# A change to a kernel

A Trainium2 kernel in Tile. Each change is traced through the code before it is run; then its result is given, and at the end why.

## The inputs

From the reference program:

~~~python
kernel_name = 'mk_adaln_d1_jaxref_r4_555c22'
~~~

The reference program's inputs, by name, type and shape:

~~~text
L0_attn_x: float32 [4, 512, 512]
L0_attn_Wq: float32 [512, 2048]
L0_attn_bq: float32 [2048]
L0_attn_Wk: float32 [512, 2048]
L0_attn_bk: float32 [2048]
L0_attn_Wv: float32 [512, 2048]
L0_attn_bv: float32 [2048]
L0_attn_Wo: float32 [2048, 512]
L0_attn_bo: float32 [512]
L0_ffn_gate_weight: float32 [8, 512]
L0_ffn_w_gate: float32 [8, 352, 512]
L0_ffn_w_up: float32 [8, 352, 512]
L0_ffn_w_down: float32 [8, 512, 352]
L0_ffn_sw_gate: float32 [704, 512]
L0_ffn_sw_up: float32 [704, 512]
L0_ffn_sw_down: float32 [512, 704]
L0_c: float32 [4, 512]
L0_wmod: float32 [512, 3072]
~~~

## The kernel

This version passes the check below. Parts that the changes do not touch are left out, as marked.

~~~python
from contextlib import ExitStack
import concourse.bass as bass
import concourse.tile as tile
from concourse import mybir
from concourse._compat import with_exitstack
from concourse.masks import make_causal_mask, make_identity
F32 = mybir.dt.float32
AF = mybir.ActivationFunctionType
ALU = mybir.AluOpType
AX = mybir.AxisListType
PSUM = bass.MemoryType.PSUM
P = 128
B, S, D = 4, 512, 512
H, DH = 16, 128
NE, F, NSH = 8, 352, 2
NC = D // P
NTB = S // P
GH = 4
NG = H // GH
HW = S // 2
QT = S // H
FCH = [(0, 128), (128, 128), (256, 96)]
FS = NSH * F
NSC = FS // P
FT = FS - NSC * P
assert 2 * FT == P and NSC == 5
EW = 2 * NC * F + len(FCH) * D
SQ = 4 * 2 * P
FK = 3
FL = FS // 2 - 2 * P
ND = 4
SW = NSC * SQ + NC * P + 4 * FK * HW
EGU = 2 * NC * F
TOPK = 2
CAP = B * S
NT = TOPK * B * S // P + NE - 1
NA = NT - 3
NFILL = 15
NROW = NE * CAP + (NE - 1) * P
I32 = mybir.dt.int32
MASKED = -3.0e38
EPS = 1e-5
SA, CA, GA, SB, CB, GB = range(6)
# ... lines 44 to 62 left out
):
    nc = tc.nc
    qscale = DH**-0.5
    ENG = mybir.EngineType
    const = ctx.enter_context(tc.tile_pool(name="const", bufs=1))
    psum = ctx.enter_context(tc.tile_pool(name="psum", bufs=2, space=PSUM))
    small = ctx.enter_context(tc.tile_pool(name="small", bufs=4))
    work = ctx.enter_context(tc.tile_pool(name="work", bufs=2))
    banks = ExitStack()
    psum2 = banks.enter_context(tc.tile_pool(name="psum2", bufs=1, space=PSUM))
    def bank(tag, name):
        if tag in ("ps", "pt"):
            return psum.tile([P, 512], F32, tag=tag, name=name)
        bufs = {"w": 3, "po": 1}[tag]
        return psum2.tile([P, 512], F32, tag=tag, bufs=bufs, name=name)
    ident = const.tile([P, P], F32, name="ident")
    make_identity(nc, ident)
    cmask = const.tile([P, P], F32, name="cmask")
    make_causal_mask(nc, cmask, mask_val=MASKED)
    ones = const.tile([P, P], F32, name="ones")
    nc.gpsimd.memset(ones, 1.0)
    before = const.tile([P, P], F32, name="before")
    nc.gpsimd.affine_select(
        out=before,
        in_=ones,
        compare_op=ALU.is_gt,
        fill=0.0,
        base=0,
        pattern=[[1, P]],
        channel_multiplier=-1,
    )
    rank = const.tile([P, NE], F32, name="rank")
    slot0 = const.tile([P, NE], F32, name="slot0")
    full = const.tile([P, B * NTB], F32, name="full")
    ltri = const.tile([P, NE, NE], F32, name="ltri")
    tileno = const.tile([P, NT], F32, name="tileno")
# ... lines 99 to 103 left out
    for k in range(B * NTB):
        nc.gpsimd.memset(full[:, k : k + 1], float(k * P))
    for i in range(NT):
        nc.gpsimd.memset(tileno[:, i : i + 1], float(i))
    nothing = const.tile([P, P], F32, name="nothing")
    nc.gpsimd.memset(nothing, 0.0)
    dram = ctx.enter_context(tc.tile_pool(name="dram", bufs=1, space=bass.MemoryType.DRAM))
    xs = dram.tile([NROW, D], F32, name="xs")
    ys = dram.tile([NT * P, D], F32, name="ys")
    cT = const.tile([P, NC, B], F32, name="cT")
    nc.sync.dma_start(out=cT, in_=cond)
    bqT = const.tile([P, H], F32, name="bqT")
    bkT = const.tile([P, H], F32, name="bkT")
    bvT = const.tile([P, H], F32, name="bvT")
    gwT = const.tile([P, NC, NE], F32, name="gwT")
    mod = const.tile([P, 2, NC, B], F32, name="mod")
    hots = [const.tile([P, B * NTB, NE], F32, name=f"hots_{k}") for k in range(TOPK)]
    cw = [const.tile([P, B * NTB], F32, name=f"cw_{k}") for k in range(TOPK)]
    slots = [const.tile([P, B * NTB], I32, name=f"slots_{k}") for k in range(TOPK)]
    at = const.tile([P, B * NTB, NE], F32, name="at")
    seen = const.tile([P, B * NTB + 1, NE], F32, name="seen")
    nc.gpsimd.memset(seen[:, 0, :], 0.0)
    xr = dram.tile([B - 1, P, NTB * D], F32, name="xr")
    h2 = dram.tile([B, P, 4, 2, HW], F32, name="h2")
    xres = {}
    sums = {
        "wq": dram.tile([H // 2, P, 5 * 2 * DH], F32, name="sums_q"),
        "wk": dram.tile([H // 2, P, 5 * 2 * DH], F32, name="sums_k"),
        "wv": dram.tile([NG, P, 5 * 4 * DH], F32, name="sums_v"),
        "wo": dram.tile([NG, P, 2 * 6 * HW], F32, name="sums_o"),
        "ws": dram.tile([NSC, P, 7, 2, P], F32, name="sums_s"),
        "sdn": dram.tile([P, 7, FK, HW], F32, name="sums_d"),
    }
    mod_rows = dram.tile([6, B, D], F32, name="mod_rows")
    cs = small.tile([P, NC, B], F32, tag="cs", bufs=1, name="cs")
    nc.scalar.activation(cs, cT, AF.Silu)
    def load_wmod(pool, tag, sec):
        wm = pool.tile([P, NC, D], F32, tag=tag, bufs=1, name=f"wm_{sec}")
        nc.sync.dma_start(
            out=wm,
            in_=wmod[:, sec * D : (sec + 1) * D].rearrange("(c p) n -> p c n", p=P),
        )
        return wm
    def modulate(sec, wm):
        pm = bank("ps", f"pm_{sec}")[:B, :]
        for c in range(NC):
            nc.tensor.matmul(
                pm, lhsT=cs[:, c, :], rhs=wm[:, c, :], start=(c == 0), stop=(c == NC - 1)
            )
        row = work.tile([B, D], F32, tag="gy", name=f"row_{sec}")
# ... lines 154 to 157 left out
        else:
            sgn = work.tile([B, D], F32, tag="gy", name=f"sgn_{sec}")
# ... lines 160 to 165 left out
        if sec in (SA, CA):
            pt = bank("pt", f"pmt_{sec}")
            for c in range(NC):
                nc.tensor.transpose(
                    pt[:, c * B : (c + 1) * B], row[:, c * P : (c + 1) * P], ident[:B, :B]
                )
            nc.vector.tensor_copy(
                mod[:, sec].rearrange("p c b -> p (c b)"), pt[:, : NC * B]
            )
        else:
            nc.sync.dma_start(out=mod_rows[sec], in_=row)
    def spread(dst, sec, b=None):
        if b is None:
            src = mod_rows[sec].unsqueeze(0).to_broadcast([P, B, D])
        else:
            src = mod_rows[sec, b : b + 1, :].to_broadcast([P, D])
        nc.sync.dma_start(out=dst, in_=src)
    ga_bc = const.tile([P, D], F32, name="ga_bc")
# ... lines 184 to 186 left out
    def normed(b, n, fine=(1,)):
        if n == 1:
            src = xh = late["first"]
        else:
            src = xres[b]
            xh = late["x"]
            rows = late["mod"]
            for t in range(NTB):
                nc.vector.tensor_mul(src[:, t, :], src[:, t, :], ga_bc)
                nc.gpsimd.tensor_add(src[:, t, :], src[:, t, :], xh[:, t, :])
                yield
        mv = small.tile([P, NTB, 2], F32, tag="mv", name=f"mv_{n}_{b}")
        for t in range(NTB):
            st = small.tile([P, 6], F32, tag="st", name=f"st_{n}_{b}_{t}")
            nc.vector.bn_stats(st, src[:, t, :])
            nc.vector.bn_aggr(mv[:, t, :], st)
            if t in fine:
                yield
        rstd = small.tile([P, NTB], F32, tag="rstd", name=f"rstd_{n}_{b}")
        nc.vector.tensor_scalar_add(rstd, mv[:, :, 1], EPS)
        nc.scalar.activation(rstd, rstd, AF.Ln)
        nc.scalar.activation(rstd, rstd, AF.Exp, scale=-0.5)
        idle = n == 2 and b == B - 1
        if idle:
            less = small.tile([P, NTB], F32, tag="less", name=f"less_{n}_{b}")
            nc.vector.scalar_tensor_tensor(
                less, mv[:, :, 0], -1.0, rstd, op0=ALU.mult, op1=ALU.mult
            )
        yield
        for t in range(NTB):
            if not idle:
                nc.vector.tensor_scalar(
                    xh[:, t, :],
                    src[:, t, :],
                    mv[:, t, 0:1],
                    rstd[:, t : t + 1],
                    op0=ALU.subtract,
                    op1=ALU.mult,
                )
            else:
                nc.scalar.activation(
                    xh[:, t, :],
                    src[:, t, :],
                    AF.Identity,
                    bias=less[:, t : t + 1],
                    scale=rstd[:, t : t + 1],
                )
            if n == 2:
                nc.vector.tensor_mul(xh[:, t, :], xh[:, t, :], rows[0])
                nc.gpsimd.tensor_add(xh[:, t, :], xh[:, t, :], rows[1])
            if t in fine:
                yield
        late[b] = xh
    def turned_block(b, n, xh, c):
        pt = bank("pt", f"pln_{n}_{b}_{c}")
        for t in range(NTB):
            nc.tensor.transpose(
                pt[:, t * P : (t + 1) * P], xh[:, t, c * P : (c + 1) * P], ident
            )
        return pt
    def turn(b, c, xh, dst):
        pt = turned_block(b, 1, xh, c)
        kh, c2 = divmod(c, 2)
        dst = dst[:, 2 * kh : 2 * kh + 2, c2, :]
        pt = pt.rearrange("p (s w) -> p s w", s=2)
        scale, shift = mod[:, CA, c, b : b + 1], mod[:, SA, c, b : b + 1]
        if c2 == 0:
            nc.scalar.activation(dst, pt, AF.Identity, bias=shift, scale=scale)
        else:
            nc.vector.tensor_scalar(
                dst, pt, scale, shift, op0=ALU.mult, op1=ALU.add
            )
    def bc(a):
        return a.unsqueeze(2).to_broadcast([P, NTB, NE])
    def route(b, xh):
        def t8(tag):
            return small.tile([P, NTB, NE], F32, tag=tag, bufs=2, name=f"{tag}_{b}")
        def t1(tag):
            return small.tile([P, NTB], F32, tag=tag, bufs=2, name=f"{tag}_{b}")
        sc, red = t8("sc"), t1("red")
        hTs = {}
        def logits(c):
            pl = bank("w", f"prt_{b}_{c}")[:, : NTB * NE]
            for t in range(NTB):
                nc.tensor.matmul(
# ... lines 272 to 278 left out
            if c == 0:
                nc.vector.tensor_copy(sc, pl)
            else:
                nc.vector.tensor_add(sc, sc, pl)
        for c in range(NC):
            pt = turned_block(b, 2, xh, c)
            hTs[c] = work.tile([P, S], F32, tag="gy", name=f"hT_{b}_{c}")
            nc.scalar.copy(hTs[c], pt)
            nc.sync.dma_start(
                out=h2[b, :, c // 2 * 2 : c // 2 * 2 + 2, c % 2, :],
# ... lines 289 to 302 left out
        def top(k):
            best, first = t1(f"m{k}"), t1(f"f{k}")
            hot = hots[k][:, blks, :]
            nc.vector.tensor_reduce(best, sc, AX.X, ALU.max)
            nc.vector.tensor_tensor(hot, sc, bc(best), ALU.is_equal)
            nc.vector.tensor_tensor(
                hot, hot, rank.unsqueeze(1).to_broadcast([P, NTB, NE]), ALU.mult
            )
            nc.vector.tensor_reduce(first, hot, AX.X, ALU.max)
            nc.vector.tensor_tensor(hot, hot, bc(first), ALU.is_equal)
            return best, hot
# ... lines 314 to 332 left out
        if b == B - 1:
            yield
        pr = bank("pt", f"prk_{b}")[:, : NTB * NE]
        nc.tensor.matmul(
            pr, lhsT=before, rhs=hit.rearrange("p t e -> p (t e)"), start=True, stop=False
# ... lines 338 to 352 left out
        for k, hot in ((0, hot1), (1, hot2)):
# ... lines 354 to 357 left out
            for t in range(NTB):
                sent = nc.gpsimd.indirect_dma_start(
# ... lines 360 to 363 left out
                    in_=xh[:, t, :],
                    in_offset=None,
                )
                tc.declare_no_dep(sent.ins, group="sent", reason="no two tokens share a slot")
                tc.add_to_no_dep_group("sent", sent.ins)
        yield
    def plan_tiles(shp):
        late["plan"] = []
        def t(tag, *dims, dt=F32):
            return shp.tile([P, *dims], dt, tag=tag, name=tag)
        def over(a, n):
            return a.unsqueeze(1).to_broadcast([P, n, a.shape[1]])
        def each(a, n):
            return a.unsqueeze(2).to_broadcast([P, a.shape[1], n])
        pn = bank("pt", "pn")[:, :NE]
        nc.tensor.matmul(pn, lhsT=ones, rhs=seen[:, B * NTB, :], start=True, stop=True)
        count = t("count", NE)
# ... lines 381 to 385 left out
        tiles = t("tiles", NE)
# ... lines 387 to 392 left out
        yield
        past = t("past", NT, NE)
        nc.vector.tensor_tensor(past, each(tileno, NE), over(ends, NT), ALU.is_ge)
        which = t("which", NT)
        nc.vector.tensor_reduce(which, past, AX.X, ALU.add)
        nc.vector.tensor_scalar_min(which, which, float(NE - 1))
        expert_of = t("expert_of", NT, dt=I32)
        nc.vector.tensor_copy(expert_of, which)
        yield
# ... lines 402 to 404 left out
        )
        nc.vector.tensor_tensor(past, past, over(step, NT), ALU.mult)
        nc.vector.tensor_reduce(which, past, AX.X, ALU.add)
        nc.vector.scalar_tensor_tensor(
            which, tileno, float(P), which, op0=ALU.mult, op1=ALU.add
        )
        row_of = t("row_of", NT, dt=I32)
        nc.vector.tensor_copy(row_of, which)
        late["plan"] = [expert_of, row_of]
        used = t("used", 1, dt=I32)
        nc.vector.tensor_copy(used, ends[:, NE - 1 :])
        late["used"] = used
        yield
        move = t("move", NE)
# ... lines 419 to 432 left out
    PROD = [(0, 0), (1, 2), (6, 3), (3, 6), (4, 1), (5, 5), (2, 4)]
    def sums_of_a(eng, w):
        eng.tensor_add(w[:, 4], w[:, 2], w[:, 3])
        eng.tensor_sub(w[:, 2], w[:, 0], w[:, 2])
        eng.tensor_sub(w[:, 5], w[:, 4], w[:, 0])
        eng.tensor_sub(w[:, 6], w[:, 1], w[:, 5])
    def sums_of_b(eng, w):
        eng.tensor_sub(w[:, 4], w[:, 3], w[:, 1])
        eng.tensor_sub(w[:, 1], w[:, 1], w[:, 0])
        eng.tensor_sub(w[:, 5], w[:, 3], w[:, 1])
        eng.tensor_sub(w[:, 6], w[:, 5], w[:, 2])
    def most_of_b(eng, w):
        eng.tensor_sub(w[:, 4], w[:, 3], w[:, 1])
        eng.tensor_add(w[:, 5], w[:, 4], w[:, 0])
        eng.tensor_sub(w[:, 6], w[:, 5], w[:, 2])
    def rest_of_b(eng, w):
        eng.tensor_sub(w[:, 1], w[:, 1], w[:, 0])
    att = left.enter_context(tc.tile_pool(name="att", bufs=2))
    wts = right.enter_context(tc.tile_pool(name="wts", bufs=2, side="right"))
    def seven(name, n, mm, take, places=None):
        def product(k):
            w = bank("w", f"w{k}_{name}")[:, :n]
            mm(k - 1, w)
            return w
        def tmp(k):
            if places:
                return places[k]
            return att.tile([P, n], F32, tag=f"{k}_{n}", bufs=1, name=f"{k}_{name}")
        p1, u2, u3 = (tmp(k) for k in ("p1", "u2", "u3"))
        p5 = tmp("p5") if "p5" in take else None
        take["p1"](p1, product(1))
        yield
# ... lines 465 to 471 left out
        if "p5" in take:
            take["p5"](p5, w5)
        take["22"](p5 if "p5" in take else w5, u3)
        u4 = None
        if "u4" in take:
            u4 = tmp("p1")
            take["u4"](u4, p5 if "p5" in take else w5, u2)
        yield
        take["21"](product(4), u3)
        yield
        take["12"](product(3), *((p5, u2) if u4 is None else (u4,)))
    sbk = const.tile([P, H], F32, name="sbk")
    dbk = const.tile([P, H // 2], F32, name="dbk")
    dbq = const.tile([P, H // 2], F32, name="dbq")
    def load_quadrants(tag, src, j, b, n=2 * DH, bufs=2):
        w = wts.tile([P, 7, 2, n // 2], F32, tag=tag, bufs=bufs, name=f"{tag}_{b}_{j}")
        flat = w.rearrange("p q c n -> p (q c n)")
        if b == 0:
            nc.sync.dma_start(out=flat[:, : 4 * n], in_=src[j])
            sums_of_a(nc.gpsimd, w)
        else:
            nc.sync.dma_start(out=flat[:, : 2 * n], in_=src[j, :, : 2 * n])
            nc.sync.dma_start(out=flat[:, 2 * n :], in_=sums[tag][j])
        return w
    def save_sums(tag, j, b, w):
        if b == 0:
            nc.sync.dma_start(
                out=sums[tag][j], in_=w[:, 2:].rearrange("p q c n -> p (q c n)")
            )
    def load_wq(b, j):
        return load_quadrants("wq", wq, j, b)
    def load_wk(b, i):
        return load_quadrants("wk", wk, i, b)
    def load_wv(b, g):
        return load_quadrants("wv", wv, g, b, n=4 * DH, bufs=1)
    def load_wo(b, g):
        w = att.tile([P, 2, 7, HW], F32, tag="wo", bufs=1, name=f"wo_{b}_{g}")
        src = wo[g].rearrange("p (h q n) -> p h q n", h=2, q=4)
        if b == 0:
            nc.sync.dma_start(out=w[:, :, :4], in_=src)
            sums_of_b(nc.gpsimd, w.rearrange("p h q n -> p q h n"))
        else:
            nc.sync.dma_start(out=w[:, :, 0], in_=src[:, :, 0])
            nc.sync.dma_start(
# ... lines 516 to 520 left out
        def mm(i, dst):
            sa, sb_ = PROD[i]
            for c in range(2):
                nc.tensor.matmul(
                    dst,
                    lhsT=w[:, sa, c, :],
                    rhs=h7[b][:, sb_, c, :],
                    start=c == 0,
                    stop=c == 1,
                )
        tokens = qT.rearrange("p (t j) -> p t j", j=H)
        def out(r, s):
            return tokens[:, s * HW : (s + 1) * HW, j + r * (H // 2)]
# ... lines 534 to 552 left out
        def mm(k, dst):
            sa, sb_ = PROD[k]
            for c in range(2):
                nc.tensor.matmul(
                    dst,
                    lhsT=w[:, sa, c, :],
                    rhs=h7[b][:, sb_, c, :],
                    start=c == 0,
                    stop=c == 1,
                )
        def out(r, s):
            return kT[:, r, s * HW : (s + 1) * HW]
        def biased(o, p, bias):
            nc.scalar.activation(o, p, AF.Identity, bias=bias, scale=qscale)
        def add(o, p, u, scale=qscale):
            nc.vector.scalar_tensor_tensor(o, p, scale, u, op0=ALU.mult, op1=ALU.add)
        def u3(o, p, u):
            biased(o, p, dbk[:, i : i + 1])
            nc.gpsimd.tensor_add(o, o, u)
# ... lines 572 to 587 left out
    def halves(a):
        return a.rearrange("p (t n) -> p t n", t=2)
    def project_v(b, g, w, v):
        def mm(k, dst):
            sa, sb_ = PROD[k]
            for t2 in range(2):
                for c in range(2):
                    nc.tensor.matmul(
                        dst[:, t2 * HW : (t2 + 1) * HW],
                        lhsT=h7[b][:, sb_, c, t2 * P : (t2 + 1) * P],
                        rhs=w[:, sa, c, :],
                        start=t2 == 0 and c == 0,
                        stop=t2 == 1 and c == 1,
                    )
        def out(r, s):
            return v[:, 2 * s : 2 * s + 2, r * HW : (r + 1) * HW]
# ... lines 604 to 622 left out
        def mm(k, dst):
            sa, sb_ = PROD[k]
            for t2 in range(2):
                for hp in range(2):
                    nc.tensor.matmul(
                        dst[:, t2 * HW : (t2 + 1) * HW],
                        lhsT=oSs[hp][:, sa, t2 * P : (t2 + 1) * P],
                        rhs=w[:, hp, sb_, :],
                        start=t2 == 0 and hp == 0,
                        stop=t2 == 1 and hp == 1,
                    )
        def into(r, s):
            return xres[b][:, 2 * r : 2 * r + 2, s * HW : (s + 1) * HW]
        def add(eng, r, s, *terms):
            for t in terms:
                eng.tensor_add(into(r, s), into(r, s), halves(t))
        def last(p, p5, u2):
            add(nc.vector, 0, 1, p)
            add(nc.gpsimd, 0, 1, p5, u2)
        def less(p, u3):
            nc.vector.tensor_sub(into(1, 0), into(1, 0), halves(p))
            add(nc.gpsimd, 1, 0, u3)
        def first(p, p1):
            add(nc.vector, 0, 0, p)
            add(nc.gpsimd, 0, 0, p1)
# ... lines 648 to 662 left out
    QO = [i * (i + 1) // 2 * P for i in range(NTB)]
    KO = [0, 512, 896, 1152]
    def scores(name, u, h, qT, kT, prob):
        rsum = small.tile([P, NTB], F32, tag="rsum", name=f"rsum_{name}")
        for i in range(NTB):
            n = (i + 1) * P
            ps = bank("ps", f"ps_{name}_{i}")
            q0 = h * S + i * P
            nc.tensor.matmul(
# ... lines 672 to 678 left out
            nmax = small.tile([P, 1], F32, tag="nmax", name=f"nmax_{name}_{i}")
# ... lines 680 to 689 left out
    def attend(name, u, h, prob, v, oS):
        probT = att.tile([P, 10 * P], F32, tag="probT", bufs=1, name=f"probT_{name}")
        for js in ((0,), (1,), (2, 3)):
            pt = bank("pt", f"ppt_{name}_{js[0]}")
            at = 0
            for j in js:
                for i in range(j, NTB):
                    nc.tensor.transpose(
                        pt[:, at : at + P],
                        prob[:, QO[i] + j * P : QO[i] + (j + 1) * P],
                        ident,
# ... lines 701 to 703 left out
            if js[0] != 1:
                nc.vector.tensor_copy(dst, pt[:, :at])
            else:
                nc.scalar.copy(dst, pt[:, :at])
            yield
        po = bank("po", f"po_{name}")
        for j in range(NTB):
            nc.tensor.matmul(
# ... lines 712 to 725 left out
    h7, late = {}, {}
    def load_first(b):
        late["first"] = work.tile([P, NTB, D], F32, tag="xh", bufs=1, name=f"xh_1_{b}")
        nc.sync.dma_start(
            out=late["first"], in_=x[b].rearrange("(t p) d -> p t d", p=P)
        )
    def open_out(b):
        xres[b] = work.tile([P, NTB, D], F32, tag="xres", bufs=1, name=f"xres_{b}")
        nc.sync.dma_start(
            out=xres[b], in_=bo.unsqueeze(1).to_broadcast([P, NTB, D])
        )
    def load_for_second(b):
        late["x"] = work.tile([P, NTB, D], F32, tag="xh", bufs=1, name=f"xh_2_{b}")
        nc.sync.dma_start(out=late["x"], in_=x[b].rearrange("(t p) d -> p t d", p=P))
        spread(ga_bc, GA, b)
        late["mod"] = [
            work.tile([P, D], F32, tag=f"rows{k}", bufs=1, name=f"rows{k}_{b}")
            for k in range(2)
        ]
        spread(late["mod"][0], CB, b)
        spread(late["mod"][1], SB, b)
# ... lines 747 to 754 left out
    def quadrants(b):
        h7[b] = att.tile([P, 7, 2, HW], F32, tag="h7", bufs=1, name=f"h7_{b}")
        for c in range(NC):
            turn(b, c, late["first"], h7[b])
            if c == NC - 1:
                sums_of_b(nc.vector, h7[b])
            else:
                yield
    NGB = B * NG
    kTs, vs, oSs, wos, qTs = {}, {}, {}, {}, {}
    def next_k(G, q):
        b, g = divmod(G, NG)
        kTs[G, q] = att.tile(
            [P, 2, S], F32, tag=f"kT{q}", bufs=2 - q, name=f"kT_{b}_{g}_{q}"
        )
        i = 2 * G + q
        w = wk_t.pop(0)
        save_sums("wk", i, b, w)
        yield from project_k(b, 2 * g + q, w, kTs[G, q])
        if i + 2 < 2 * NGB:
            wk_t.append(load_wk(*divmod(i + 2, H // 2)))
    def next_q(b, j):
        if j == 0:
            qTs[b] = att.tile([P, H * S], F32, tag="qT", bufs=1, name=f"qT_{b}")
        w = wq_t.pop(0)
        save_sums("wq", j, b, w)
        yield from project_q(b, j, w, qTs[b])
        i = b * (H // 2) + j + 2
        if i < B * (H // 2):
            wq_t.append(load_wq(*divmod(i, H // 2)))
    def queries(b):
        return in_order(*(next_q(b, j) for j in range(H // 2)))
    def next_v(G):
        b, g = divmod(G, NG)
        vs[G] = att.tile([P, NTB, GH * DH], F32, tag="v", bufs=1, name=f"v_{G}")
        w = wv_t.pop(0)
        save_sums("wv", g, b, w)
        yield from project_v(b, g, w, vs[G])
        if G + 1 < NGB:
            wv_t.append(load_wv(*divmod(G + 1, NG)))
    def next_o(G):
        b, g = divmod(G, NG)
        w = wos.pop(G)
        if b == 0:
            nc.sync.dma_start(
                out=sums["wo"][g].rearrange("p (h q) -> p h q", h=2),
                in_=w[:, :, 1:].rearrange("p h q n -> p h (q n)"),
            )
        yield from project_out(b, g, oSs.pop(G), w)
        if (G + 1) % NG:
            wos[G + 1] = load_wo(*divmod(G + 1, NG))
    def first_half(G, u, prob):
        b, g = divmod(G, NG)
        yield from scores(f"{G}_{u}", u, g * GH + u, qTs[b], kTs[G, u // 2], prob)
    def second_half(G, u, prob):
        if u % 2 == 0:
            oSs.setdefault(G, []).append(
                att.tile([P, 7, HW], F32, tag="oS", bufs=3, name=f"oS_{G}_{u}")
            )
        h = G % NG * GH + u
        yield from attend(f"{G}_{u}", u, h, prob, lambda: vs[G], oSs[G][-1])
    def second_norm(b):
        yield from normed(b, 2)
        nc.sync.dma_start(out=xr[b], in_=xres[b].rearrange("p t d -> p (t d)"))
        yield
        yield from route(b, late[b])
    def shared_sums():
        n = HW // ND
        for k in range(NSC):
            w = wts.tile([P, 7, 2, P], F32, tag="wq", name=f"ws_sums_{k}")
# ... lines 825 to 831 left out
        for k in range(ND):
            w = wts.tile([P, 7 * 2 * P], F32, tag="wq", name=f"sdn_sums_{k}")
# ... lines 834 to 843 left out
    def by_turns(*gens):
        gens = list(gens)
        while gens:
            for gen in list(gens):
                if next(gen, gens) is gens:
                    gens.remove(gen)
                yield
    def in_order(*gens):
        for gen in gens:
            while next(gen, gens) is not gens:
                yield
            yield
    def steps(gen, n):
        for k in range(n):
            next(gen)
            if k + 1 < n:
                yield
    def weave(main, n, fill, count):
        done = 0
        for k in range(n):
            next(main, None)
            while done * n < count * (k + 1):
                done += 1
                next(fill, None)
    def weave_at(main, plan, fill, side=None, spots=()):
        for k, n in enumerate(plan):
            next(main)
            for _ in range(n):
                next(fill)
            if k in spots:
                next(side)
        assert next(main, main) is main
    def drain(gen):
        for _ in gen:
            pass
    SEVEN = 7
    def rest_of_modulation():
        secs = (GA, SB, CB, GB)
        wm = load_wmod(work, "xh", secs[0])
        for k, sec in enumerate(secs):
            yield
            yield
            modulate(sec, wm)
            if k + 1 < len(secs):
                wm = load_wmod(work, "xh", secs[k + 1])
    PLANS = [
# ... lines 890 to 894 left out
    FIRST = [
# ... lines 896 to 900 left out
    OPENING = [
# ... lines 902 to 906 left out
    LAST = PLANS[:3] + [(0,) * 8]
    with tc.manual_schedule(engines={ENG.PE, ENG.DVE, ENG.Activation, ENG.SP}):
# ... lines 909 to 917 left out
        drain(next_k(0, 0))
        fill = by_turns(next_v(0), rest_of_modulation())
        weave(queries(0), 8 * SEVEN, fill, 18)
        drain(fill)
        pending, prepare = None, shared_sums()
        for G in range(NGB):
            b, g = divmod(G, NG)
            if G == 0:
                plans, fill = FIRST, in_order(next_k(G, 1), next_k(G + 1, 0))
            elif g == 0:
                plans = OPENING
                fill = in_order(next_o(G - 1), next_k(G, 1), next_k(G + 1, 0))
            elif G == NGB - 1:
                plans, fill = LAST, in_order(next_k(G, 1), next_v(G), next_o(G - 1))
            else:
                plans = PLANS
                fill = in_order(
                    next_k(G, 1), next_v(G), next_o(G - 1), next_k(G + 1, 0)
                )
            for u in range(GH):
                prob = att.tile([P, 10 * P], F32, tag="prob", name=f"prob_{G}_{u}")
                parts = [first_half(G, u, prob)]
                if pending is not None:
                    parts.append(second_half(*pending))
                pending = (G, u, prob)
# ... lines 943 to 954 left out
                elif g == 3 and u == 2 and b + 1 < B:
                    side = in_order(quadrants(b + 1))
                    spots = (0, 1, 3, 5)
                main = by_turns(*parts)
                next(parts[0])
                weave_at(main, plans[u], fill, side if spots else None, spots)
                if (G, u) == (NGB - 1, 1):
                    right.close()
                    shp = right.enter_context(
                        tc.tile_pool(name="shared", bufs=1, side="right")
                    )
                    ws = [
                        shp.tile([P, 7, 2, P], F32, tag=f"ws{k}", name=f"ws{k}")
                        for k in range(NSC)
                    ]
                    wst = shp.tile([P, NC, P], F32, name="wst")
# ... lines 971 to 976 left out
                if g == 3 and u == 3 and b + 1 < B:
                    long = in_order(second_half(*pending), next_v(G + 1))
                    weave(queries(b + 1), 8 * SEVEN, long, 4 + SEVEN)
                    pending = None
                if b == B - 1 and g < 3:
                    next(prepare, None)
                if b + 1 < B:
                    if (g, u) == (2, 0):
                        load_first(b + 1)
                if (g, u) == (0, 1):
                    wos[G] = load_wo(b, 0)
                if (g, u) == (0, 2 if b > 0 else 1):
                    open_out(b)
                if (g, u) == (3, 2):
                    load_for_second(b)
                if G == 1 and u == 0:
                    nc.sync.dma_start(
                        out=ys[NA * P :, :].rearrange("(p n) (c w) -> p (n c) w", p=P, w=P),
                        in_=nothing.unsqueeze(1).to_broadcast([P, (NT - NA) * NC, P]),
                    )
                k, n = GH * G + u - 1, NROW // P // NFILL
                if 0 <= k < NFILL:
                    nc.sync.dma_start(
                        out=xs[k * n * P : (k + 1) * n * P, :].rearrange(
                            "(p n) (c w) -> p (n c) w", p=P, w=P
                        ),
                        in_=nothing.unsqueeze(1).to_broadcast([P, n * NC, P]),
                    )
        drain(second_half(*pending))
        drain(next_o(NGB - 1))
    left.close()
    moe = left.enter_context(tc.tile_pool(name="moe", bufs=2, reuse_waits="tile"))
    gb_bc = moe.tile([P, B, D], F32, tag="gb_bc", bufs=1, name="gb_bc")
    sdn = moe.tile([P, 7, FK, HW], F32, tag="sdn", bufs=1, name="sdn")
    half = B // 2
    h2s, hids = {}, {}
    phase = []
    wdn = [moe.tile([P, EW - EGU], F32, tag=f"wdn{j}", bufs=1, name=f"wdn{j}") for j in range(2)]
    for b in range(half):
        h2s[b] = moe.tile([P, 7, 2, HW], F32, tag="h2", name=f"h2s_{b}")
    wgu = [moe.tile([P, EGU], F32, tag=f"wgu{j}", bufs=1, name=f"wgu{j}") for j in range(2)]
    def load_h2(b):
        if b not in h2s:
            h2s[b] = moe.tile([P, 7, 2, HW], F32, tag="h2", name=f"h2s_{b}")
        nc.sync.dma_start(
            out=h2s[b][:, :4].rearrange("p q c n -> p (q c n)"),
            in_=h2[b].rearrange("p q c n -> p (q c n)"),
        )
    def flat_of(a):
        return a.rearrange("p q c n -> p (q c n)")
    gate = wgu[1][:, : 2 * S].rearrange("p (b n) -> p b n", b=2)
    up = wgu[0][:, 3 * S : 5 * S].rearrange("p (b n) -> p b n", b=2)
    AT = {0: (0, 0), 1: (1, 0), 2: None, 3: (0, 2), 4: (1, 2)}
    def open_hidden(b):
        hids[b] = phase[-1].tile([P, 2, 4, FK, HW], F32, tag="hid", bufs=1, name=f"hid_{b}")
        nc.gpsimd.memset(hids[b][FL:, :, :, 1, :], 0.0)
    def halves2(a):
        return a.rearrange("p b (s n) -> p b s n", s=2)
    def shared_tail(b):
        pt = bank("w", f"pst_{b}")
        for c in range(NC):
            nc.tensor.matmul(
                pt,
                lhsT=wst[:, c, :],
                rhs=h2s[b][:, c // 2 * 2 : c // 2 * 2 + 2, c % 2, :],
                start=(c == 0),
                stop=(c == NC - 1),
            )
        sg = gate[:, b % 2]
        nc.scalar.activation(sg[FT:, :], pt[:FT, :], AF.Silu)
        for k in range(2):
            rows = slice(FT + k * FT // 2, FT + (k + 1) * FT // 2)
            nc.vector.tensor_mul(
                hids[b // 2 * 2][FT:FL, b % 2, k::2, 1, :],
                halves(sg[rows]),
                halves(pt[rows]),
            )
    def shared_hidden(b, k):
        def mm(i, dst):
            sa, sb_ = PROD[i]
            for n in range(2):
                for c in range(2):
                    nc.tensor.matmul(
                        dst[:, n * HW : (n + 1) * HW],
                        lhsT=ws[k][:, sa, c, :],
                        rhs=h2s[b + n][:, sb_, c, :],
                        start=(n == 0 and c == 0),
                        stop=(n == 1 and c == 1),
                    )
        def out(a, s):
            return a[:, :, s * HW : (s + 1) * HW]
        def first(p, p1):
            nc.vector.tensor_add(out(gate, 0), halves(p), halves(p1))
            nc.scalar.activation(out(gate, 0), out(gate, 0), AF.Silu)
        def last(p, u4):
            nc.vector.tensor_add(out(gate, 1), halves(p), halves(u4))
            nc.scalar.activation(out(gate, 1), out(gate, 1), AF.Silu)
        yield from seven(
            f"s_{b}_{k}",
            S,
            mm,
            {
                "p1": lambda o, p: nc.scalar.copy(o, p),
                "u2": lambda o, p, u: nc.vector.tensor_add(o, p, u),
                "11": first,
                "u3": lambda o, p, u: nc.vector.tensor_add(o, p, u),
                "22": lambda p, u3: nc.vector.tensor_add(out(up, 1), halves(p), halves(u3)),
                "u4": lambda o, p, u2: nc.vector.tensor_add(o, p, u2),
                "21": lambda p, u3: nc.vector.tensor_sub(out(up, 0), halves(u3), halves(p)),
                "12": last,
            },
            {key: wgu[0][:, n * S : (n + 1) * S] for n, key in enumerate(("p1", "u2", "u3"))},
        )
    def keep_hidden(b, k):
        hid, g, u = hids[b], halves2(gate), halves2(up)
        if AT[k] is not None:
            kh, kc = AT[k]
            nc.vector.tensor_mul(hid[:, :, kh::2, kc, :], g, u)
            return
        for kh in range(2):
            rows = slice(kh * FT, (kh + 1) * FT)
            nc.vector.tensor_mul(hid[:FT, :, kh::2, 1, :], g[rows], u[rows])
    def hidden_slots(b, n):
        if n == 1:
            place = flat_of(h2s[b + 1])
            places = [place[:, q * FK * HW : (q + 1) * FK * HW] for q in range(3)]
        else:
            x1, x2 = wdn if b == 0 else [flat_of(w) for w in ws[:2]]
            places = [x1[:, : FK * HW], x1[:, FK * HW : 2 * FK * HW], x2[:, : FK * HW]]
        return [hids[b][:, n, q] for q in range(4)] + [
            q.rearrange("p (c n) -> p c n", c=FK) for q in places
        ]
    def hidden_sums(slots7, cs):
        a11, a12, a21, a22, s4, s5, s6 = (a[:, cs] for a in slots7)
        nc.vector.tensor_add(s4, a21, a22)
        yield
        nc.vector.tensor_sub(s5, s4, a11)
        yield
        nc.vector.tensor_sub(a21, a11, a21)
        yield
        nc.vector.tensor_sub(s6, a12, s5)
        yield
    def shared_down(b, n, slots7):
        bn = b + n
        def mm(i, dst):
            sa, sb_ = PROD[i]
            for t2 in range(2):
                for c in range(FK):
                    rows = FL if c == 1 else P
                    nc.tensor.matmul(
                        dst[:, t2 * HW : (t2 + 1) * HW],
                        lhsT=slots7[sa][:rows, c, t2 * P : (t2 + 1) * P],
                        rhs=sdn[:rows, sb_, c, :],
                        start=(t2 == 0 and c == 0),
                        stop=(t2 == 1 and c == FK - 1),
                    )
        def gb(s):
            return gb_bc[:, bn, s * HW : (s + 1) * HW].unsqueeze(1).to_broadcast([P, 2, HW])
        def sy():
            return halves(work.tile([P, D], F32, tag="gy", name=f"sy_{bn}"))
        def into(r, s):
            return xres[bn][:, 2 * r : 2 * r + 2, s * HW : (s + 1) * HW]
        def add(r, s, *terms, sub=None):
            if b >= half:
                if sub is not None:
                    nc.vector.tensor_sub(into(r, s), into(r, s), halves(sub))
                for a in terms:
# ... lines 1144 to 1152 left out
            y = sy()
            if sub is not None:
                nc.vector.tensor_sub(y, halves(terms[0]), halves(sub))
            else:
                nc.vector.tensor_add(y, halves(terms[0]), halves(terms[1]))
            nc.vector.tensor_mul(y, y, gb(s))
            nc.vector.tensor_add(into(r, s), into(r, s), y)
        def u4(o, p, u2):
            nc.vector.tensor_add(o, p, u2)
            if b >= half:
                nc.vector.tensor_add(into(0, 1), into(0, 1), halves(o))
        def last(p, u4):
            add(0, 1, p, *(() if b >= half else (u4,)))
        places = {
            key: flat_of(h2s[b])[:, q * S : (q + 1) * S] for q, key in enumerate(("p1", "u2", "u3"))
# ... lines 1168 to 1193 left out
                yield
        keep_hidden(b, NSC - 1)
        drain(hidden_sums(slots7, slice(2, 3)))
        more = hidden_slots(b, 1)
        sums7 = hidden_sums(more, slice(0, 3))
        for n, _ in enumerate(in_order(shared_down(b, 0, slots7))):
            if 1 < n < 6:
                next(sums7)
            yield
        yield from in_order(shared_down(b, 1, more))
    NSEV = NSC * SEVEN
    expert = {}
    def other(i):
        if i < 2 or i >= NA:
            return {}
        return dict(
            cond=expert[i] != expert[i - 2]
        )
    def load_in(i):
        expert[i] = e = nc.sync.value_load(
            late["plan"][0][0:1, i : i + 1], min_val=0, max_val=NE - 1
        )
        nc.sync.dma_start(
            out=wgu[i % 2],
            in_=wexp[bass.ds(e, 1), :, :EGU].rearrange("o p w -> p (o w)"),
            **other(i),
        )
    def load_rows(i):
        r = nc.sync.value_load(late["plan"][1][0:1, i : i + 1], min_val=0, max_val=NROW - P)
        if "xt" not in late:
            late["xt"] = moe.tile([P, NTB, D], F32, tag="xr1", bufs=1, name="xt")
        xt = late["xt"][:, i % 3, :]
        nc.sync.dma_start(out=xt, in_=xs[bass.ds(r, P), :])
        return xt
    def load_down(i):
        e = expert[i]
        nc.sync.dma_start(
            out=wdn[i % 2],
            in_=wexp[bass.ds(e, 1), :, EGU:].rearrange("o p w -> p (o w)"),
            **other(i),
        )
    def tile_in(i, xt):
        pt = bank("pt", f"pxt_{i}")
        for c in range(NC):
            nc.tensor.transpose(
                pt[:, c * P : (c + 1) * P], xt[:, c * P : (c + 1) * P], ident
            )
        xT = phase[-1].tile([P, NC, P], F32, tag="xT", name=f"xT_{i}")
        nc.vector.tensor_copy(xT.rearrange("p c s -> p (c s)"), pt)
        return xT
    def tile_hidden(i, xT):
        pg = bank("w", f"pgt_{i}")
        pu = bank("ps", f"put_{i}")
        for k, ps in enumerate((pg, pu)):
            for c in range(NC):
                at = (k * NC + c) * F
                nc.tensor.matmul(
                    ps[:, :F],
                    lhsT=xT[:, c, :],
                    rhs=wgu[i % 2][:, at : at + F],
                    start=(c == 0),
                    stop=(c == NC - 1),
                )
        sg = phase[-1].tile([P, F], F32, tag="tsg", name=f"tsg_{i}")
        nc.scalar.activation(sg, pg[:, :F], AF.Silu)
        ht = phase[-1].tile([P, F], F32, tag="ht", name=f"ht_{i}")
        nc.vector.tensor_mul(ht, sg, pu[:, :F])
        return ht
    def tile_turn(i, ht):
        pt = bank("pt", f"pht_{i}")
        for k, (f0, fn) in enumerate(FCH):
            nc.tensor.transpose(pt[:fn, k * P : (k + 1) * P], ht[:, f0 : f0 + fn], ident)
        hT_t = phase[-1].tile([P, len(FCH), P], F32, tag="hTt", name=f"hTt_{i}")
        nc.vector.tensor_copy(
            hT_t[:, 0:2, :].rearrange("p k s -> p (k s)"), pt[:, : 2 * P]
        )
        nc.scalar.copy(hT_t[:96, 2, :], pt[:96, 2 * P : 3 * P])
        return hT_t
    def tile_down(i, hT_t):
        py = bank("po", f"pyt_{i}")
        for k, (_, fn) in enumerate(FCH):
            nc.tensor.matmul(
                py,
                lhsT=hT_t[:fn, k, :],
                rhs=wdn[i % 2][:fn, k * D : (k + 1) * D],
                start=(k == 0),
                stop=(k == len(FCH) - 1),
            )
        yt = phase[-1].tile([P, D], F32, tag="yt", name=f"yt_{i}")
        nc.scalar.copy(yt, py)
        return yt
    def keep(i, yt):
        nc.sync.dma_start(out=ys[i * P : (i + 1) * P, :], in_=yt)
    def finish(bt):
        b, t = divmod(bt, NTB)
        nc.sync.dma_start(out=out[b, t * P : (t + 1) * P, :], in_=xres[b][:, t, :])
    y_sb = {}
    def fetch(n, bt):
        if n % 2 == 0:
            place = wdn[n // 2 % 2][:, : TOPK * D]
        else:
            if "y" not in late:
                late["y"] = work.tile([P, 2, TOPK * D], F32, tag="xh", bufs=1, name="y_sb")
            place = late["y"][:, n // 2 % 2, :]
        y_sb[n] = place.rearrange("p (k d) -> p k d", k=TOPK)
        for k in range(TOPK):
            nc.gpsimd.indirect_dma_start(
                out=y_sb[n][:, k, :],
                out_offset=None,
                in_=ys,
                in_offset=bass.IndirectOffsetOnAxis(ap=late["plan"][2][k][:, bt : bt + 1], axis=0),
            )
    def combine(n, bt):
        b, t = divmod(bt, NTB)
        x_t, (y1, y2) = xres[b][:, t, :], (y_sb[n][:, k, :] for k in range(TOPK))
        w1, w2 = (cw[k][:, bt : bt + 1] for k in range(TOPK))
        if b >= half:
            nc.vector.scalar_tensor_tensor(x_t, y1, w1, x_t, op0=ALU.mult, op1=ALU.add)
            yield
            nc.vector.scalar_tensor_tensor(x_t, y2, w2, x_t, op0=ALU.mult, op1=ALU.add)
            return
        nc.scalar.mul(y1, y1, w1)
        yield
        nc.vector.scalar_tensor_tensor(y2, y2, w2, y1, op0=ALU.mult, op1=ALU.add)
        nc.vector.tensor_mul(y2, y2, gb_bc[:, b, :])
        nc.gpsimd.tensor_add(x_t, x_t, y2)
        finish(bt)
    def divided():
        load_xr(2, moe, "xr0")
        rgb = phase[-1].tile([P, 2, D], F32, tag="rgb", bufs=1, name="rgb")
        for n in range(2):
            for c in range(NC):
                cols = slice(c * P, (c + 1) * P)
                nc.vector.reciprocal(rgb[:, n, cols], gb_bc[:, half + n, cols])
                yield
        for b in range(half, B):
            for t in range(NTB):
                nc.gpsimd.tensor_mul(xres[b][:, t, :], xres[b][:, t, :], rgb[:, b - half, :])
                yield
    with tc.manual_schedule(engines={ENG.PE, ENG.DVE, ENG.Activation, ENG.SP}):
        load_h2(0)
        load_h2(1)
        nc.sync.dma_start(out=sdn, in_=sums["sdn"])
        spread(gb_bc, GB)
        def load_xr(b, pool, tag):
            xres[b] = pool.tile([P, NTB, D], F32, tag=tag, bufs=1, name=f"xr_{b}")
            nc.sync.dma_start(out=xres[b].rearrange("p t d -> p (t d)"), in_=xr[b])
        def open_phase(name):
            while phase:
                phase.pop()
                parts.close()
            phase.append(parts.enter_context(tc.tile_pool(name=name, bufs=2)))
        parts = ExitStack()
        open_phase("half1")
        load_xr(0, moe, "xr0")
        open_hidden(0)
        shared_tail(0)
        sums_of_b(nc.gpsimd, h2s[0])
        shared_tail(1)
        sums_of_b(nc.vector, h2s[1])
        def slots_found():
            yield from in_order(normed(B - 1, 2, (0, 1, 2)))
            for _ in range(4):
                yield
            yield from in_order(route(B - 1, late[B - 1]))
            late["steps"] = plan_tiles(shp)
            for _ in range(4):
                next(late["steps"])
                yield
            next(late["steps"])
            yield
        main, fill = shared(0), slots_found()
        for _ in range(NSEV):
            next(main)
            next(fill, None)
        drain(fill)
        load_xr(1, work, "xh")
        next(main)
        load_in(0)
        load_in(1)
        for _ in range(SEVEN - 1):
            next(main)
        load_down(0)
        load_down(1)
        xts = {0: load_rows(0), 1: load_rows(1)}
        drain(main)
        for b in range(half):
            nc.sync.dma_start(out=xr[b], in_=xres[b].rearrange("p t d -> p (t d)"))
        open_phase("tiles")
        turned = {0: tile_in(0, xts.pop(0))}
        flat, ready = {}, divided()
        for i in range(NA + 1):
            if i < NA:
                ht = tile_hidden(i, turned.pop(i))
                if i + 2 < NA:
                    load_in(i + 2)
                    xts[i + 2] = load_rows(i + 2)
                if i + 1 < NA:
                    turned[i + 1] = tile_in(i + 1, xts.pop(i + 1))
            if i >= 1:
                yt = tile_down(i - 1, flat.pop(i - 1))
                if i + 1 < NA:
                    load_down(i + 1)
                keep(i - 1, yt)
            if i < NA:
                flat[i] = tile_turn(i, ht)
            next(late["steps"], None)
            if i == 4:
                load_h2(2)
                load_h2(3)
            if i >= 6:
                next(ready, None)
            if i == 8:
                most_of_b(nc.gpsimd, h2s[2])
                most_of_b(nc.gpsimd, h2s[3])
        used = nc.values_load(
            late["used"][0:1, 0:1],
            min_val=0,
            max_val=NT,
        )
        with tc.If(used > NA):
            for i in range(NA, NT):
                load_in(i)
                xt = load_rows(i)
                load_down(i)
                ht = tile_hidden(i, tile_in(i, xt))
                keep(i, tile_down(i, tile_turn(i, ht)))
        open_phase("half2")
        order = [bt for b in (0, 2, 3, 1) for bt in range(b * NTB, (b + 1) * NTB)]
        open_hidden(2)
        load_xr(0, moe, "xr1")
        shared_tail(2)
        shared_tail(3)
        rest_of_b(nc.gpsimd, h2s[2])
        rest_of_b(nc.gpsimd, h2s[3])
        for m in range(4):
            fetch(m, order[m])
        def combined():
            for m, bt in enumerate(order):
                if m == 3 * NTB:
                    load_xr(1, moe, "xr1")
                yield from combine(m, bt)
                if m + 4 < len(order):
                    fetch(m + 4, order[m + 4])
                yield
        main, fill = shared(2), combined()
        weave(main, 4, iter(()), 0)
        weave(main, NSEV - 6, fill, 6 * NTB)
        weave(main, 5, iter(()), 0)
        weave(main, 2 * SEVEN - 2, fill, 2 * NTB)
        drain(main)
        drain(fill)
        parts.close()
    banks.close()
    left.close()
    right.close()
def kernel(**inputs):
    import numpy as np
    import concourse.bacc as bacc
    from concourse.bass_utils import run_bass_kernel_spmd
    a = {k.removeprefix("L0_"): np.asarray(v) for k, v in inputs.items()}
    def per_head(v):
        return v.reshape(H, DH).T
    def by_chunk(w):
        e, k, n = w.shape
        c = -(-k // P)
        full = np.zeros((e, c * P, n), w.dtype)
        full[:, :k] = w
        return full.reshape(e, c, P, n).transpose(0, 2, 1, 3).reshape(e, P, c * n)
    def chunked(w):
        return w.T.reshape(NC, P, w.shape[0]).transpose(1, 0, 2)
    def by_quadrant(w, r):
        n = w.shape[-1]
        w = w.reshape(2, 2, P, 2, r, n)
        return w.transpose(4, 2, 3, 0, 1, 5).reshape(r, P, 8 * n)
    def downs_by_quadrant(w):
        m, r, h = FT, NSC * P, FT // 2
        rows = [
            [(0, P), (2 * P, m), (r, h), (3 * P, P)],
            [(P, P), (2 * P + m, m), (r + h, h), (4 * P, P)],
        ]
        q = np.zeros((2, FK, P, 2, HW), w.dtype)
        for k, (first, mid, tail, last) in enumerate(rows):
            for c, p, (n0, n) in ((0, 0, first), (1, 0, mid), (1, m, tail), (2, 0, last)):
                q[k, c, p : p + n] = w[n0 : n0 + n].reshape(n, 2, HW)
        q = q.transpose(2, 0, 3, 1, 4).reshape(P, 4 * FK, ND, HW // ND)
        return q.transpose(0, 2, 1, 3).reshape(P, 4 * FK * HW)
    wk_h = a["attn_Wk"].reshape(D, H, DH)
    wv_h = a["attn_Wv"].reshape(D, H, DH)
    wo_h = a["attn_Wo"].reshape(H, DH, D)
    given = {
        "x": a["attn_x"],
        "wq": by_quadrant(a["attn_Wq"].reshape(D, 2, H // 2, DH), H // 2),
        "wk": by_quadrant(
            wk_h.reshape(D, H // 2, 2, DH).transpose(0, 2, 1, 3), H // 2
        ),
        "wv": by_quadrant(
            wv_h.reshape(D, NG, 2, 2 * DH).transpose(0, 2, 1, 3), NG
        ),
        "wo": wo_h.reshape(NG, 2, 2, DH, 2, HW)
# ... lines 1494 to 1510 left out
        "wshr": np.concatenate(
            [
# ... lines 1513 to 1517 left out
                by_chunk(
                    np.concatenate(
                        [a["ffn_sw_gate"].T[:, NSC * P :], a["ffn_sw_up"].T[:, NSC * P :]], 1
                    )[None]
                )[0],
                downs_by_quadrant(a["ffn_sw_down"].T),
# ... lines 1524 to 1529 left out
    for name, v in given.items():
        v = np.ascontiguousarray(v)
        arrays[f"in_{name}_dram"] = v
        args.append(
            nc.dram_tensor(
# ... lines 1535 to 1537 left out
    args.append(nc.dram_tensor("out_0_dram", (B, S, D), F32, kind="ExternalOutput").ap())
# ... lines 1539 to 1543 left out
~~~

## The check

Each version is built for the chip and then run in the instruction-level simulator with its race detector on. The run must end, and the outputs must be finite and agree with the reference within bounds. A version can fail by a data race, a semaphore race, a deadlock, NaN or inf, wrong values, a read of memory that it has not written, or a refusal by the build. The simulator fills memory that was never written with NaN and refuses most reads of bytes that still belong to an earlier tile. Tile gives a tile its slot at its first write; tiles of one tag take their slots in the order in which the code first writes them, while other ready work may be reordered; a deadlock over slots is found when the kernel is built.

## Change 1, to the kernel above

~~~diff
--- before.py
+++ after.py
@@ -1032,7 +1032,7 @@
         nc.gpsimd.memset(hids[b][FL:, :, :, 1, :], 0.0)
     def halves2(a):
         return a.rearrange("p b (s n) -> p b s n", s=2)
-    def shared_tail(b):
+    def tail_products(b):
         pt = bank("w", f"pst_{b}")
         for c in range(NC):
             nc.tensor.matmul(
@@ -1042,6 +1042,8 @@
                 start=(c == 0),
                 stop=(c == NC - 1),
             )
+        return pt
+    def shared_tail(b, pt):
         sg = gate[:, b % 2]
         nc.scalar.activation(sg[FT:, :], pt[:FT, :], AF.Silu)
         for k in range(2):
@@ -1347,9 +1349,9 @@
         open_phase("half1")
         load_xr(0, moe, "xr0")
         open_hidden(0)
-        shared_tail(0)
+        shared_tail(0, tail_products(0))
         sums_of_b(nc.gpsimd, h2s[0])
-        shared_tail(1)
+        shared_tail(1, tail_products(1))
         sums_of_b(nc.vector, h2s[1])
         def slots_found():
             yield from in_order(normed(B - 1, 2, (0, 1, 2)))
@@ -1390,6 +1392,8 @@
                     xts[i + 2] = load_rows(i + 2)
                 if i + 1 < NA:
                     turned[i + 1] = tile_in(i + 1, xts.pop(i + 1))
+            if i == NA:
+                tails = [tail_products(b) for b in range(half, B)]
             if i >= 1:
                 yt = tile_down(i - 1, flat.pop(i - 1))
                 if i + 1 < NA:
@@ -1403,14 +1407,11 @@
                 load_h2(3)
             if i >= 6:
                 next(ready, None)
+            if i == 12:
+                used = nc.values_load(late["used"][0:1, 0:1], min_val=0, max_val=NT)
             if i == 8:
                 most_of_b(nc.gpsimd, h2s[2])
                 most_of_b(nc.gpsimd, h2s[3])
-        used = nc.values_load(
-            late["used"][0:1, 0:1],
-            min_val=0,
-            max_val=NT,
-        )
         with tc.If(used > NA):
             for i in range(NA, NT):
                 load_in(i)
@@ -1419,18 +1420,18 @@
                 ht = tile_hidden(i, tile_in(i, xt))
                 keep(i, tile_down(i, tile_turn(i, ht)))
         open_phase("half2")
-        order = [bt for b in (0, 2, 3, 1) for bt in range(b * NTB, (b + 1) * NTB)]
+        order = [bt for b in (0, 2, 1, 3) for bt in range(b * NTB, (b + 1) * NTB)]
         open_hidden(2)
         load_xr(0, moe, "xr1")
-        shared_tail(2)
-        shared_tail(3)
+        shared_tail(2, tails[0])
+        shared_tail(3, tails[1])
         rest_of_b(nc.gpsimd, h2s[2])
         rest_of_b(nc.gpsimd, h2s[3])
         for m in range(4):
             fetch(m, order[m])
         def combined():
             for m, bt in enumerate(order):
-                if m == 3 * NTB:
+                if m == NTB + 2:
                     load_xr(1, moe, "xr1")
                 yield from combine(m, bt)
                 if m + 4 < len(order):
~~~

### Trace

1. The diff, hunk by hunk.
 - `shared_tail(b)` splits into `tail_products(b)` (PSUM tag "w", four matmuls over `wst` and `h2s[b]`) and `shared_tail(b, pt)` (`gate`, `hids`).
 - In half1 both parts are called back to back.
 - At `i == NA` the products for b = 2, 3 are made early, before `tile_down(35)`; two "w" banks stay live.
 - `values_load` of `used` moves from after the tile loop to `i == 12`.
 - `order` changes from batches (0, 2, 3, 1) to (0, 2, 1, 3).
 - The half2 tails use `tails`.
 - `load_xr(1, moe, "xr1")` moves from m = 12 to m = 6.

2. Half1. `shared_tail(0, tail_products(0))` evaluates the products first, then silu and the multiplies. The instruction order is the old one. Closed.

3. Do the early products read the right bytes? `load_h2(2)` and `load_h2(3)` run at i = 4 and write quadrants 0..3. `most_of_b` at i = 8 writes `w[:, 4]`, `w[:, 5]`, `w[:, 6]` only. The products read `h2s[b][:, c // 2 * 2 : c // 2 * 2 + 2, c % 2, :]`, that is quadrants 0..3. `rest_of_b` rewrites quadrant 1, and it still comes after the products. `wst` lives in `shp`, open until the end. The values match the old ones.

4. Do the held banks starve the conditional block? NT = 2\*4\*512/128 + 7 = 39 and NA = 36, so the block runs i = 36, 37, 38 and takes `pgt_36`, `pgt_37`, `pgt_38` from "w" (3 bufs). `pst_2` and `pst_3` hold two, and their last readers stand after the block. Slots come from a free pool, so the third bank, freed by `pgt_35`'s readers, serves `pgt_36`; its readers (`Silu` into `sg`) run inside the block, and `pgt_37` takes the same bank next. A strict rotation would instead put `pgt_37` on `pst_2`'s bank and lock up, but the allocation is by free slots. No cycle follows, at the price of serial use of one bank.

5. Is `gate` free for the late `shared_tail`? `sg = gate[:, b % 2]` lies in `wgu[1]`, written by `load_in` and read by the tile matmuls. `shared_tail` still stands after `open_phase("half2")`, behind all of them. Nothing moved there.

6. Is `used` written before i = 12? `slots_found` steps `plan_tiles` five times, and `drain(fill)` ends it before the tile loop. The printed yields put `late["used"] = used` right behind `late["plan"]`, which `load_in(0)` already needs, and it is set before the third printed yield; some of the generator is left out, but the loop has also given it further steps by i = 12. The tile is in `shp` under its own tag, bufs 1. The register lives about 24 trips longer; no printed line overwrites it.

7. Is `load_xr(1)` at m = 6 safe for "xr1"? The slot holds `xres[0]`, whose last uses are `combine` and `finish` at m = 0..3. At m = 6 those are all issued, so the new tile waits only on earlier DMAs. `xr[1]` was written to DRAM before the tile phase. Batch 1 is first combined at m = 8, after the load. Batch 2 sits on "xr0" and batch 3 keeps its `xres` tile. This one is sound.

8. Are the gathers paired correctly? `fetch(m + 4, order[m + 4])` and `combine(m, bt)` both index through `order`, and the four places cycle by n alone. Permuting the order changes no place.

9. What does the order do to batch 3? For `b >= half`, `combine` only adds `w1*y1` and `w2*y2` to `x_t`: no `gb_bc` factor and no `finish`. `divided()` divided `xres[2]` and `xres[3]` by `gb_bc` beforehand. So the multiplication by `gb_bc` and the store of batch 3 must come later. Nothing after `drain(fill)` does either, hence they belong to `shared_down(2, 1, more)`, whose `add` is partly left out.

10. When does batch 3 get combined? Each bt takes two steps of `combined()`: one yield inside `combine`, one after the fetch. `weave(main, NSEV - 6, fill, 6 * NTB)` gives 24 steps, 12 blocks: formerly batches 0, 2, 3, now 0, 2, 1. Batch 3 falls to `weave(main, 2 * SEVEN - 2, fill, 2 * NTB)`: 8 fill steps over 12 main steps.

11. Where is `main` then? Earlier weaves took 4 + 29 + 5 = 38 steps. In half1 the hidden part spans 35 steps, step 36 enters `shared_down(0, 0)` (after it `load_in` overwrites `gate`), and six more end it before `load_down` overwrites `wdn`. So `shared_down(2, 0)` is steps 36–42 and `shared_down(2, 1)` steps 43–49, provided the left-out part of `shared` counts alike for b = 2.

12. The last weave by hand (`done * 12 < 8 * (k + 1)`, main first): fills come at k = 0, 1, 3, 4, 6, 7, 9, 10, that is after main steps 39, 40, 42, 43, 45, 46, 48, 49. Block t = 0 of batch 3 is done after 40, t = 1 after 43, t = 2 after 46, and t = 3 gets y1 after step 48 and y2 after step 49.

13. Against `seven`: its printed tail runs "22" in the fifth step, "21" in the sixth and "12" in the seventh: steps 47, 48, 49. `into(1, s)` covers t = 2 and 3. Its two quadrants get their last shared terms at steps 47 and 48. Could the scaling and store be put off behind everything? The latest point in `shared_down(2, 1)` is step 49, and the second add for t = 3 is emitted after that step.

14. Does the dependency tracking mend this? It keeps the program order: the store reads `xres[3][:, 3, :]`, then `scalar_tensor_tensor` writes it. So there is no race, and the bytes in `out` lack `w2*y2` for 128 tokens. If the scaling is done by quadrant, `w1*y1` also misses the `gb_bc` factor or the store. In the former order batch 1 stood here, which scales its own y and calls `finish` itself, so it was independent of `main`.

15. Weighing. The bank holding of step 4 is only a possible deadlock and closes under free-slot allocation; the moved `used` and the "xr1" load close. The order change fails on every schedule, since program order itself puts part of batch 3's expert sum after its scaling and store. All values stay finite. The forecast is a finite mismatch in the last token block of batch 3; the unseen lines of `shared_down` and `shared` leave a little doubt.

Verdict before the run: it gives wrong values (chance of passing: 6 in 100).

### Result

The version deadlocked.

~~~text
DeadlockException: Deadlock detected!
Tile pgt_36_11769 (needed by I-11740, BassTileConditionalBlock from kernel.py::1415) is waiting for a slot of tag 'w' of pool 'psum2' (bufs=3); only 2 of that tag's slots are held (by pst_2_11723, pst_3_11728), but this control-flow block can't start until as many are free as its body uses.
If the tiles on a line above must be live at the same time, raise bufs= for their tag or give some of them another tag.
  line 1540, in kernel: with tile.TileContext(nc) as tc:
~~~

## Trying a fix

The message says that the conditional block cannot start: `pgt_36` needs a slot of tag 'w' in 'psum2' (bufs=3), `pst_2` and `pst_3` hold two, and the block wants all that its body uses free beforehand. The body makes `pgt_36` to `pgt_38`, so three. The holders' readers, in `shared_tail`, stand behind the block. Step 4 let one bank serve in turn inside it. The early `tails = ...` line set this off. Here the products leave PSUM before the block: every bank tag is used inside it and `gate` is reloaded there, so two idle "gy" tiles keep them. Steps 9 to 14 show a second, likely fault: batch 3 is combined beside `shared_down(2, 1)`. Its fill steps must come earlier.

~~~diff
--- before.py
+++ after.py
@@ -1394,5 +1394,9 @@
                     turned[i + 1] = tile_in(i + 1, xts.pop(i + 1))
             if i == NA:
-                tails = [tail_products(b) for b in range(half, B)]
+                tails = []
+                for b in range(half, B):
+                    kept = work.tile([P, S], F32, tag="gy", name=f"tail_{b}")
+                    nc.scalar.copy(kept, tail_products(b))
+                    tails.append(kept)
             if i >= 1:
                 yt = tile_down(i - 1, flat.pop(i - 1))
@@ -1440,7 +1444,5 @@
         main, fill = shared(2), combined()
         weave(main, 4, iter(()), 0)
-        weave(main, NSEV - 6, fill, 6 * NTB)
-        weave(main, 5, iter(()), 0)
-        weave(main, 2 * SEVEN - 2, fill, 2 * NTB)
+        weave(main, NSEV - 6, fill, 8 * NTB)
         drain(main)
         drain(fill)
~~~

The copies are the only readers of `pst_2` and `pst_3`, so all three "w" banks are free at the block. "gy" has two slots of 512 columns, and no printed line in the tile phase or the block uses it, so SBUF does not grow. All 32 steps of `combined()` now fall within main steps 5 to 33, before `shared_down(2, 0)` at 36. Left-out lines and the early `used` register remain a risk; passing is likely. Chance of passing: 80 in 100.

The patched version passed the check.

The run confirms that the block starts once `pst_2` and `pst_3` are copied out; the patched version was not run on a chip. The first hunk cures the slot fault with two copies; the second moves the last combines ahead of the last main steps. The message shows that one free slot is too few for the block; it does not show whether the body needs two or, as the try says, three. The second hunk rests on a guess at left-out lines of `shared` and `shared_down`; no run tested it alone, so its fault is not proven.

## Why change 1 failed

A Tile `If` block is scheduled as a discrete unit, and by the message it cannot start until as many slots of a tag are free as its body uses. Here `pst_2` and `pst_3` are first written before the block and read behind it: the `Silu` that reads them writes into `gate`, a part of `wgu[1]`, which `load_in(37)` in the block writes too, so their release waits for the block. Before the change both tail products were first written behind the block and held no slot at its start.

On a chip. The build stops while the instructions are being ordered, so no program exists and nothing reaches a chip.

The trace in hindsight. Step 4 went wrong. It visited the right place and counted the banks correctly, then concluded "No cycle follows". That assumed the block could start on one free slot. Slots do change hands inside it, as its six "pt" tiles share two, but that does not lower what must be free at its start to one. Three `bank("w", ...)` calls in the body against 3 bufs less two held tiles showed the risk. Step 15 then held that it "closes under free-slot allocation", so the forecast of wrong values missed the deadlock.

Steps 9 to 14 named a second fault, batch 3 combined too late. The patched version keeps the new `order` and, by the trace's count, ends the combining at main step 33, ahead of `shared_down(2, 0)`. Whether the failing version would also have given wrong values is not known; the build stopped first.

To carry over. When tiles are first written before a Tile `If` block that does not use them and their last readers must wait for it, subtract them from their tag's bufs and compare the rest with the slots of that tag the block's body uses, since the block does not start until that many are free; count up to one slot for each tile the body opens, but never more than bufs.
